# A change to a kernel

A Trainium2 kernel in raw Bass. Each change is traced through the code before it is run; then its result is given, and at the end why.

## The inputs

From the reference program:

~~~python
kernel_name = 'mk_adj_preln_d2_adj_r2_82ae85'
~~~

The reference program's inputs, by name, type and shape:

~~~text
x: float32 [16, 512, 128]
adj: bool [512, 512]
L0_gnn_W_qkv: float32 [128, 384]
L0_gnn_b_qkv: float32 [384]
L0_gnn_W_out: float32 [128, 128]
L0_gnn_b_out: float32 [128]
L1_gnn_Wl: float32 [128, 128]
L1_gnn_Wg: float32 [128, 128]
L1_gnn_Wv: float32 [128, 128]
L1_gnn_Wo: float32 [128, 128]
~~~

## The kernel

This version passes the check below. Parts that the changes do not touch are left out, as marked.

~~~python
from contextlib import ExitStack
import concourse.bass as bass
from concourse import mybir
F32 = mybir.dt.float32
F32R = mybir.dt.float32r
BF16 = mybir.dt.bfloat16
I32 = mybir.dt.int32
ALU = mybir.AluOpType
ACT = mybir.ActivationFunctionType
P = 128
LN_EPS = 1e-5
KERNEL_EPS = 1e-8
W_LOCAL, W_GLOBAL = 0.9, 0.1
BIG = 2.0 ** 100
LEAST_SQUARE = KERNEL_EPS * KERNEL_EPS
Q_PARTS = (0, 0, 0, 1, 1, 2)
K_PARTS = (0, 1, 2, 0, 1, 0)
SLOTS = 32
LAG = 21
MASK_BY_PE = (1, 2, 3)
AT = {
    "hT": (-26,), "q": (-24,), "k": (-22,), "v": (-15,), "max_turn": (16, 32),
# ... lines 23 to 36 left out
FIRST = min(min(at) for at in AT.values())
LAST = max(max(at) for at in AT.values()) + 1
class Signal:
    def __init__(self, sem, per, step):
        self.sem, self.per, self.step = sem, per, step
def reached(engine, signal, batch, nth=None):
    count = (batch * signal.per + (signal.per if nth is None else nth)) * signal.step
    if count > 0:
        engine.wait_ge(signal.sem, count)
def graph_blocks(nc, x, adj, w_qkv, b_qkv, w_out, b_out, w_l, w_g, w_v, w_o, out):
    B, N, D = x.shape
    H = 8
    DH = D // H
    T = N // P
    GROUPS = 2
    HG = H // GROUPS
    ROWS = len(Q_PARTS) * DH
    HALF = SLOTS // GROUPS
    SETS = GROUPS * T
    SCALE = float(DH) ** -0.5
    ZC = 3 * D + 2
# ... lines 58 to 60 left out
    def due(slot, name):
        for nth, at in enumerate(AT[name]):
            batch, rest = divmod(slot - at, SLOTS)
            if rest == 0 and 0 <= batch < B:
                return batch, nth
        return None
    def tile_due(slot, lag):
        batch, u = divmod(slot - lag, SLOTS)
        return (batch, u) if 0 <= batch < B else None
    slots = range(FIRST, LAST + SLOTS * (B - 1))
    with ExitStack() as ctx:
        def sb(name, shape, dt=F32):
            return ctx.enter_context(nc.sbuf_tensor(name, shape, dt))
        def bank(name):
            return ctx.enter_context(nc.psum_tensor(name, [P, 512], F32))
        def signal(name, per=1, step=1):
            return Signal(ctx.enter_context(nc.semaphore(name)), per, step)
        wqkv_sb = sb("wqkv_sb", [P, 3 * D])
# ... lines 79 to 87 left out
        wqk_parts = sb("wqk_parts", [P, 2, 2 * D], F32R)
        wz_parts = sb("wz_parts", [P, 2, 3 * D], F32R)
        ident = sb("ident", [P, P])
        ident_b = sb("ident_b", [P, P], BF16)
        minus_half = sb("minus_half", [P, T])
        degree_floor = sb("degree_floor", [P, 2])
        adj_sb = sb("adj_sb", [P, T, N], adj.dtype)
        mask_add = sb("mask_add", [P, T, N], BF16)
        keep_t = sb("keep_t", [P, T, N], I32)
        bar_t = sb("bar_t", [P, T, N], BF16)
        mask_t = sb("mask_t", [P, T, N], BF16)
# ... lines 99 to 107 left out
        hT = sb("hT", [P, N])
        hT_parts = sb("hT_parts", [P, 2, N], F32R)
        split = sb("split", [P, 2, 3, N], BF16)
        resid = sb("resid", [P, N])
        qk_rows = sb("qk_rows", [P, 2, 2, H, N], BF16)
        v_cols = sb("v_cols", [P, 3, T, H, 32])
        scrap = sb("scrap", [P, 2, N])
# ... lines 115 to 146 left out
        adj_num = adj_rbf
        degree = sb("degree", [P, 2])
        inv_degree = sb("inv_degree", [P, 2])
        half_sum = sb("half_sum", [P, D])
        out_sb = sb("out_sb", [P, T, D])
        split_dram = nc.dram_tensor("split_dram", (2, 3, P, N), BF16, kind="Internal").ap()
        score_bank = [bank("score0"), bank("score1")]
        turned_bank = [bank("turned0"), bank("turned1")]
        pv_bank = bank("pv")
        work_bank = bank("work")
        adj_bank = [bank("adj0"), bank("adj1")]
        s_qkv_loaded = signal("setup_qkv_loaded", 5, 16)
        s_loaded = signal("setup_loaded", 6, 16)
        s_blank = signal("setup_blank")
        s_ident = signal("setup_ident")
        s_ident_b = signal("setup_ident_b")
        s_columns = signal("setup_columns")
        s_consts = signal("setup_consts")
        s_adj_cast = signal("setup_adj_cast")
        s_adj_turned = signal("setup_adj_turned", T)
        s_mask_add = signal("setup_mask_add")
        s_keep = signal("setup_keep")
        s_masks = signal("setup_masks")
        s_opened = signal("setup_opened")
        s_wv_turned = signal("setup_wv_turned")
        s_wv_copied = signal("setup_wv_copied")
        s_wvo = signal("setup_wvo")
        s_wvo_copied = signal("setup_wvo_copied")
        s_wqk_hi = signal("setup_wqk_hi")
        s_wqk_split = signal("setup_wqk_split")
        s_wz_hi = signal("setup_wz_hi")
        s_wz_split = signal("setup_wz_split")
        x_loaded = signal("x_loaded", 1, 16)
        ln_bn = signal("ln_bn")
        ln_moments = signal("ln_moments")
# ... lines 182 to 193 left out
        rest_ready = signal("rest_ready", 2)
        mid_ready = signal("mid_ready", 2)
        lo_ready = signal("lo_ready", 2)
        split_stored = signal("split_stored", 2, 16)
        rows_loaded = [signal(f"rows_loaded{h}", 2 * len(Q_PARTS), 16) for h in range(GROUPS)]
        v_filled = signal("v_filled")
        v_ready = signal("v_ready")
        scores_filled = signal("scores_filled", SLOTS)
# ... lines 202 to 258 left out
        BANK_READ = {
# ... lines 260 to 266 left out
            BANK_READ["cos", t] = (cos_ready, t + 1)
            BANK_READ["rbf", t] = (rbf_arg_ready, t + 1)
            BANK_READ["mix_cos", t] = (out_ready, t + 1)
        def bank_turns(*stages):
            turns = sorted((AT[name][nth] + SLOTS * b, order, name, nth, b)
                           for b in range(B) for order, (name, nth) in enumerate(stages))
            return [turn[2:] for turn in turns]
        work_turns = bank_turns(
            ("max_turn", 0), ("max_turn", 1), ("hT", 0), ("q", 0), ("k", 0), ("v", 0), ("y", 0), ("y", 1),
# ... lines 276 to 280 left out
        def bank_free(engine, turns, batch, name, nth=0):
            place = turns.index((name, nth, batch))
            if place:
                name, nth, batch = turns[place - 1]
                sig, count = BANK_READ[name, nth]
                reached(engine, sig, batch, count)
        block = ctx.enter_context(nc.Block())
        @block.sync
        def _(sp):
            def load_x(batch):
                sp.dma_start(x_sb[:, :, :], x[batch].rearrange("(t p) d -> p t d", p=P)).then_inc(x_loaded.sem, 16)
            load_x(0)
            for dst, src in (
                (wqkv_sb[:, :], w_qkv),
                (bias_q[:, :], b_qkv[0:D].rearrange("(p o) -> p o", o=1)),
                (bias_k[:, :], b_qkv[D:2 * D].rearrange("(p o) -> p o", o=1)),
                (bias_v[:, :], b_qkv[2 * D:3 * D].partition_broadcast(P)),
                (bias_out[:, :], b_out.partition_broadcast(P)),
            ):
                sp.dma_start(dst, src).then_inc(s_qkv_loaded.sem, 16)
            for dst, src in (
                (adj_sb[:, :, :], adj.rearrange("(t p) k -> p t k", p=P)),
                (wout_sb[:, :], w_out),
                (wz_sb[:, 0:D], w_l),
                (wz_sb[:, D:2 * D], w_g),
                (wv_sb[:, :], w_v),
                (wo_sb[:, :], w_o),
            ):
                sp.dma_start(dst, src).then_inc(s_loaded.sem, 16)
            def load_rows(batch, half):
                h0 = half * HG
                reached(sp, split_stored, batch)
                reached(sp, turned_filled, batch - 2, (half + 1) * HALF)
                for which, parts in enumerate((Q_PARTS, K_PARTS)):
                    for block_row, part in enumerate(parts):
                        src = split_dram[which, part, h0 * DH:(h0 + HG) * DH, :]
                        sp.dma_start(
                            qk_rows[block_row * DH:(block_row + 1) * DH, batch % 2, which, h0:h0 + HG, :],
                            src.rearrange("(h f) n -> f h n", f=DH)).then_inc(rows_loaded[half].sem, 16)
            for s in slots:
                if hit := due(s, "max_load"):
                    b, g = hit
# ... lines 323 to 327 left out
                    for part in range(3):
                        sp.dma_start(
                            qk_rows[ROWS + part:ROWS + part + 1, b % 2, 0, g * HG:(g + 1) * HG, :],
                            max_rows[part * HALF:(part + 1) * HALF, g, :]).then_inc(max_loaded[g].sem, 16)
                if hit := due(s, "qk_store"):
                    b, _ = hit
                    reached(sp, rows_loaded[0], b - 1)
                    reached(sp, rows_loaded[1], b - 1)
                    for which in range(2):
                        reached(sp, lo_ready, b, which + 1)
                        reached(sp, hi_ready, b, which + 1)
                        sp.dma_start(split_dram[which].rearrange("c f n -> f c n"),
                                     split[:, which, :, :]).then_inc(split_stored.sem, 16)
                if hit := due(s, "rows"):
                    load_rows(*hit)
                if (hit := due(s, "x_next")) and hit[0] + 1 < B:
# ... lines 344 to 350 left out
                    sp.dma_start(out[b].rearrange("(t p) d -> p t d", p=P),
                                 out_sb[:, :, :]).then_inc(out_stored.sem, 16)
            reached(sp, out_stored, B - 1)
            reached(sp, split_stored, B - 1)
        @block.gpsimd
        def _(pool):
            pool.memset(ident[:, :], 0.0)
            pool.memset(minus_half[:, :], -0.5).then_inc(s_blank.sem, 1)
            pool.wait_ge(s_blank.sem, 1)
            pool.affine_select(out=ident[:, :], in_=ident[:, :], compare_op=ALU.not_equal, fill=1.0, base=0,
                               pattern=[[-1, P]], channel_multiplier=1).then_inc(s_ident.sem, 1)
            pool.wait_ge(s_ident.sem, 1)
            pool.tensor_copy(ident_b[:, :], ident[:, :]).then_inc(s_ident_b.sem, 1)
            pool.memset(degree_floor[:, 0:1], KERNEL_EPS / W_LOCAL)
            pool.memset(degree_floor[:, 1:2], KERNEL_EPS / W_GLOBAL)
            pool.memset(z[:, :, 3 * D:3 * D + 1], 1.0 / W_LOCAL)
            pool.memset(z[:, :, 3 * D + 1:ZC], 1.0 / W_GLOBAL)
            pool.memset(v_cols[:, :, :, :, DH + 1:32], 0.0)
            pool.memset(v_cols[:, :, :, :, DH:DH + 1], 1.0).then_inc(s_columns.sem, 1)
            pool.wait_ge(s_columns.sem, 1)
            pool.memset(qk_rows[ROWS:P, :, 1, :, :], 1.0).then_inc(s_consts.sem, 1)
            pool.wait_ge(s_consts.sem, 1)
            pool.wait_ge(s_qkv_loaded.sem, s_qkv_loaded.per * 16)
            for s in slots:
                if hit := tile_due(s, LAG + 1):
                    b, w = hit
                    if w in by_pool:
                        if (b, w) == (0, by_pool[0]):
                            pool.wait_ge(s_keep.sem, 1)
                        reached(pool, probs_ready, b, w + 1)
                        tile = probs_t[:, w // HG % 4, w % HG, :].bitcast(I32)
                        pool.tensor_tensor(tile, tile, keep_t[:, w // HG % T, :],
                                           ALU.mult).then_inc(probs_masked.sem, 1)
                if s == 4:
                    pool.wait_ge(s_masks.sem, 1)
                    pool.affine_select(out=mask_t[:, :, :], in_=mask_t[:, :, :], compare_op=ALU.not_equal,
                                       fill=0.0, base=0, pattern=[[P, T], [-1, N]],
                                       channel_multiplier=1).then_inc(s_opened.sem, 1)
                if hit := due(s, "ln_rstd"):
# ... lines 390 to 401 left out
                    pool.tensor_tensor(ln_shift[:, :], neg_mean[:, :], rstd[:, :],
                                       ALU.mult).then_inc(ln_shifted.sem, 1)
                for which, name in enumerate(("q_split", "k_split")):
                    if hit := due(s, name):
                        b, _ = hit
                        reached(pool, split_stored, b - 1, which + 1)
                        reached(pool, rest_ready, b, which + 1)
                        pool.tensor_copy(split[:, which, 1, :], resid[:, :]).then_inc(mid_ready.sem, 1)
                        reached(pool, mid_ready, b, which + 1)
                        pool.tensor_tensor(split[:, which, 2, :], resid[:, :], split[:, which, 1, :],
                                           ALU.subtract).then_inc(lo_ready.sem, 1)
                if hit := due(s, "ln2_rstd"):
                    b, _ = hit
# ... lines 415 to 425 left out
                    pool.tensor_tensor(ln2_shift[:, :], neg_mean2[:, :], rstd2[:, :],
                                       ALU.mult).then_inc(ln2_shifted.sem, 1)
                if hit := due(s, "x_biased"):
                    b, _ = hit
                    reached(pool, x_loaded, b)
                    reached(pool, x1_ready, b - 4)
                    pool.tensor_tensor(x_resid[:, b % 4, :, :], x_sb[:, :, :],
                                       bias_out[:, :].unsqueeze(1).broadcast_to([P, T, D]),
                                       ALU.add).then_inc(x_resid_ready.sem, 1)
                if hit := due(s, "z_norms"):
                    b, _ = hit
# ... lines 437 to 448 left out
                    pool.tensor_tensor(zl_unit[:, :, :], z[:, :, 0:D],
                                       inv_norm[:, :].unsqueeze(2).broadcast_to([P, T, D]),
                                       ALU.mult).then_inc(unit_ready.sem, 1)
        @block.tensor
        def _(pe):
            pe.wait_ge(s_ident.sem, 1)
            pe.wait_ge(s_qkv_loaded.sem, s_qkv_loaded.per * 16)
            pe.wait_ge(s_wqk_split.sem, 1)
            def turn_masks():
                pe.wait_ge(s_loaded.sem, s_loaded.per * 16)
                pe.transpose(adj_bank[0][:, 0:D], wv_sb[:, :], ident[:, :]).then_inc(s_wv_turned.sem, 1)
                pe.wait_ge(s_adj_cast.sem, 1)
                for m, dst in enumerate(score_bank + turned_bank):
                    for t in range(T):
                        last = pe.transpose(dst[:, t * P:(t + 1) * P], adj_num[:, t, m * P:(m + 1) * P],
                                            ident[:, :])
                    last.then_inc(s_adj_turned.sem, 1)
                pe.wait_ge(s_wv_copied.sem, 1)
                pe.matmul(adj_bank[1][:, 0:D], wvT_sb[:, :], wo_sb[:, :], start=True,
                          stop=True).then_inc(s_wvo.sem, 1)
                pe.wait_ge(s_ident_b.sem, 1)
                pe.wait_ge(s_consts.sem, 1)
                pe.wait_ge(s_masks.sem, 1)
                pe.wait_ge(s_wz_split.sem, 1)
            def scores(b, u):
                h, t = divmod(u, T)
                if u % HALF == 0:
                    reached(pe, rows_loaded[u // HALF], b)
                reached(pe, max_ready, b, u - 1)
                pe.matmul(score_bank[u % 2][:, :], qk_rows[0:ROWS, b % 2, 0, h, t * P:(t + 1) * P],
                          qk_rows[0:ROWS, b % 2, 1, h, :], start=True, stop=True).then_inc(scores_filled.sem, 1)
            def turned_scores(b, w):
                g, k = divmod(w, HALF)
                j, hl = divmod(k, HG)
                h = g * HG + hl
                if k == 0:
                    reached(pe, max_loaded[g], b)
                reached(pe, probs_ready, b, w - 1)
                if w in by_pe:
                    pe.matmul(turned_bank[w % 2][:, :], ident_b[:, :], bar_t[:, j, :], start=True, stop=False)
                pe.matmul(turned_bank[w % 2][:, :], qk_rows[0:ROWS + 3, b % 2, 1, h, j * P:(j + 1) * P],
                          qk_rows[0:ROWS + 3, b % 2, 0, h, :], start=w not in by_pe,
                          stop=True).then_inc(turned_filled.sem, 1)
# ... lines 492 to 505 left out
            def split_product(dst, left, right):
                for part, (a, c) in enumerate(((0, 0), (0, 1), (1, 0))):
                    last = pe.matmul(dst, left(a), right(c), start=(part == 0), stop=(part == 2))
                return last
            def mix(n, at, adjacency):
                for m in range(T):
                    last = pe.matmul(adj_bank[n % 2][:, at:at + D + 2], adjacency[:, m, n * P:(n + 1) * P],
                                     z[:, m, 2 * D:ZC], start=(m == 0), stop=(m == T - 1))
                return last
            def turn_tiles(src, ready):
                for t in range(T):
                    last = pe.transpose(work_bank[:, t * P:(t + 1) * P], src(t), ident[:, :])
                last.then_inc(ready.sem, 1)
            for s in slots:
                if s == -14:
                    turn_masks()
                if hit := tile_due(s, 0):
                    scores(*hit)
                if hit := tile_due(s, LAG):
# ... lines 525 to 564 left out
                for which, name in enumerate(("q", "k")):
                    if hit := due(s, name):
                        b, _ = hit
                        reached(pe, hT_split, b)
                        bank_free(pe, work_turns, b, name)
                        split_product(work_bank[:, :], lambda a: wqk_parts[:, a, which * D:(which + 1) * D],
                                      lambda c: hT_parts[:, c, :]).then_inc(qk_filled.sem, 1)
                if hit := due(s, "v"):
                    b, _ = hit
# ... lines 574 to 602 left out
                if hit := due(s, "z"):
                    b, t = hit
                    reached(pe, h2T_split, b)
                    bank_free(pe, adj_turns[t % 2], b, "z", t)
                    split_product(adj_bank[t % 2][:, 0:3 * D],
                                  lambda a: h2T_parts[:, a, t * P:(t + 1) * P],
                                  lambda c: wz_parts[:, c, :]).then_inc(z_filled.sem, 1)
                if hit := due(s, "zgT"):
                    b, _ = hit
# ... lines 612 to 623 left out
                    turn_tiles(lambda t: zl_unit[:, t, :], zlT_filled)
        @block.vector
        def _(dve):
            dve.wait_ge(s_qkv_loaded.sem, s_qkv_loaded.per * 16)
            dve.tensor_copy(wqk_parts[:, 0, :], wqkv_sb[:, 0:2 * D]).then_inc(s_wqk_hi.sem, 1)
            dve.wait_ge(s_wqk_hi.sem, 1)
            dve.tensor_tensor(wqk_parts[:, 1, :], wqkv_sb[:, 0:2 * D], wqk_parts[:, 0, :].bitcast(F32),
                              ALU.subtract).then_inc(s_wqk_split.sem, 1)
            def cast_masks():
                dve.wait_ge(s_loaded.sem, s_loaded.per * 16)
                dve.tensor_copy(adj_num[:, :, :], adj_sb[:, :, :]).then_inc(s_adj_cast.sem, 1)
                dve.tensor_scalar(mask_add[:, :, :], adj_sb[:, :, :], BIG, -BIG, ALU.mult,
                                  ALU.add).then_inc(s_mask_add.sem, 1)
                dve.wait_ge(s_wv_turned.sem, 1)
                dve.tensor_copy(wvT_sb[:, :], adj_bank[0][:, 0:D]).then_inc(s_wv_copied.sem, 1)
                for m, src in enumerate(score_bank + turned_bank):
                    dve.wait_ge(s_adj_turned.sem, m + 1)
                    dve.tensor_copy(mask_t[:, m, :], src[:, :])
                    last = dve.tensor_copy(keep_t[:, m, :], src[:, :])
                last.then_inc(s_keep.sem, 1)
                dve.wait_ge(s_keep.sem, 1)
                dve.tensor_scalar(bar_t[:, :, :], mask_t[:, :, :], BIG, -BIG, ALU.mult,
                                  ALU.add).then_inc(s_masks.sem, 1)
                dve.wait_ge(s_wvo.sem, 1)
                dve.tensor_copy(wz_sb[:, 2 * D:3 * D], adj_bank[1][:, 0:D]).then_inc(s_wvo_copied.sem, 1)
                dve.wait_ge(s_wvo_copied.sem, 1)
                dve.tensor_copy(wz_parts[:, 0, :], wz_sb[:, :]).then_inc(s_wz_hi.sem, 1)
                dve.wait_ge(s_wz_hi.sem, 1)
                dve.tensor_tensor(wz_parts[:, 1, :], wz_sb[:, :], wz_parts[:, 0, :].bitcast(F32),
                                  ALU.subtract).then_inc(s_wz_split.sem, 1)
                dve.wait_ge(s_consts.sem, 1)
                dve.wait_ge(s_mask_add.sem, 1)
            def layer_norm_moments(b, src, bn, mv, bn_done, mv_done):
                for t in range(T):
                    last = dve.bn_stats(bn[:, t, :], src(t))
                last.then_inc(bn_done.sem, 1)
                reached(dve, bn_done, b)
                for t in range(T):
                    last = dve.bn_aggr(mv[:, t, :], bn[:, t, :])
                last.then_inc(mv_done.sem, 1)
            for s in slots:
                if s == -14:
                    cast_masks()
                if hit := tile_due(s, 0):
                    b, u = hit
                    reached(dve, scores_filled, b, u + 1)
                    if u % HALF == 0:
# ... lines 671 to 730 left out
                if hit := due(s, "hT_split"):
# ... lines 732 to 735 left out
                    dve.tensor_tensor(hT_parts[:, 1, :], hT[:, :], hT_parts[:, 0, :].bitcast(F32),
                                      ALU.subtract).then_inc(hT_split.sem, 1)
                for which, name in enumerate(("q_rest", "k_rest")):
                    if hit := due(s, name):
                        b, _ = hit
                        reached(dve, qk_filled, b, which + 1)
                        reached(dve, hi_ready, b, which + 1)
                        if which:
                            reached(dve, lo_ready, b, 1)
                        else:
                            reached(dve, lo_ready, b - 1, 2)
                        dve.scalar_tensor_tensor(resid[:, :], work_bank[:, :],
                                                 (bias_q, bias_k)[which][:, 0:1], split[:, which, 0, :],
                                                 ALU.add, ALU.subtract).then_inc(rest_ready.sem, 1)
                if hit := due(s, "v_add"):
                    b, _ = hit
                    if b == 0:
                        dve.wait_ge(s_consts.sem, 1)
                    reached(dve, v_filled, b)
                    reached(dve, pv_filled, b - 3)
                    dve.tensor_tensor(v_cols[:, b % 3, :, :, 0:DH],
                                      work_bank[:, :].rearrange("p (t h c) -> p t h c", t=T, h=H),
                                      bias_v[:, :].rearrange("p (h c) -> p h c", h=H).unsqueeze(1).broadcast_to(
                                          [P, T, H, DH]), ALU.add).then_inc(v_ready.sem, 1)
                if hit := due(s, "y_scale"):
                    b, g = hit
# ... lines 762 to 790 left out
                if hit := due(s, "zlT_lo"):
                    b, _ = hit
                    reached(dve, zlT_hi, b)
                    dve.tensor_tensor(zlT_parts[:, 1, :], work_bank[:, :], zlT_parts[:, 0, :].bitcast(F32),
                                      ALU.subtract).then_inc(zlT_split.sem, 1)
        @block.scalar
        def _(act):
            act.wait_ge(s_qkv_loaded.sem, s_qkv_loaded.per * 16)
            for s in slots:
                if s == -1:
                    act.wait_ge(s_masks.sem, 1)
                if hit := tile_due(s, LAG):
                    b, w = hit
                    k = w // HG
# ... lines 805 to 856 left out
                if hit := due(s, "yT_copy"):
                    b, _ = hit
                    reached(act, yT_filled, b)
                    act.copy(yT[:, :], work_bank[:, :]).then_inc(yT_ready.sem, 1)
                for which, name in enumerate(("q_hi", "k_hi")):
                    if hit := due(s, name):
                        b, _ = hit
                        reached(act, qk_filled, b, which + 1)
                        reached(act, split_stored, b - 1, which + 1)
                        act.activation(split[:, which, 0, :], work_bank[:, :], ACT.Identity,
                                       bias=(bias_q, bias_k)[which][:, 0:1]).then_inc(hi_ready.sem, 1)
                if hit := due(s, "h2T_hi"):
                    b, _ = hit
                    reached(act, h2T_filled, b)
                    act.copy(h2T_parts[:, 0, :], work_bank[:, :]).then_inc(h2T_hi.sem, 1)
                if hit := due(s, "z_copy"):
                    b, t = hit
# ... lines 874 to 898 left out
_INS = ["x", "adj", "L0_gnn_W_qkv", "L0_gnn_b_qkv", "L0_gnn_W_out", "L0_gnn_b_out",
        "L1_gnn_Wl", "L1_gnn_Wg", "L1_gnn_Wv", "L1_gnn_Wo"]
_OUTS = [((16, 512, 128), "float32")]
def kernel(**inputs):
# ... lines 903 to 908 left out
    for name in _INS:
        a = _np.ascontiguousarray(inputs[name])
        arrays[f"in_{name}_dram"] = a
        args.append(nc.dram_tensor(f"in_{name}_dram", a.shape, _mybir.dt.from_np(a.dtype), kind="ExternalInput").ap())
    for i, (shape, dtype) in enumerate(_OUTS):
        dt = _mybir.dt.from_np(_np.dtype(dtype))
        args.append(nc.dram_tensor(f"out_{i}_dram", shape, dt, kind="ExternalOutput").ap())
# ... lines 916 to 920 left out
~~~

## The check

Each version is built for the chip and then run in the instruction-level simulator with its race detector on. The run must end, and the outputs must be finite and agree with the reference within bounds. A version can fail by a data race, a semaphore race, a deadlock, NaN or inf, wrong values, a read of memory that it has not written, or a refusal by the build. The simulator fills memory that was never written with NaN and refuses most reads of bytes that still belong to an earlier tile. The race detector takes semaphore waits and drains, with what follows from them, as order. Queue order serves between TensorE's matmuls and transposes, except in the row-tile case below; on another engine it does not order a compute instruction's write after an earlier compute instruction's read, whatever the distance. It also counts as data races, when nothing orders them, two engines on one PSUM bank and 32-partition quadrant, reads included; two matmuls from different row tiles of one tiling mode into one bank and quadrant; and two Pool instructions in which different Q7 cores both read or both write the same 16 partitions, the cores being counted from each operand's start partition. A wait on an engine's compute instruction covers its earlier compute instructions. Most reads of SBUF or PSUM bytes last written under another tensor's name are refused, padding included.

## Change 1, to the kernel above

~~~diff
--- before.py
+++ after.py
@@ -15,6 +15,8 @@
 LEAST_SQUARE = KERNEL_EPS * KERNEL_EPS
 Q_PARTS = (0, 0, 0, 1, 1, 2)
 K_PARTS = (0, 1, 2, 0, 1, 0)
+Q_RUNS = ((0, 3), (1, 2), (2, 1))
+K_RUNS = (3, 2, 1)
 SLOTS = 32
 LAG = 21
 MASK_BY_PE = (1, 2, 3)
@@ -90,6 +92,8 @@
         ident = sb("ident", [P, P])
         ident_b = sb("ident_b", [P, P], BF16)
         minus_half = sb("minus_half", [P, T])
+        bar_bias = sb("bar_bias", [P, 1])
+        table_warm = sb("table_warm", [P, T])
         degree_floor = sb("degree_floor", [P, 2])
         adj_sb = sb("adj_sb", [P, T, N], adj.dtype)
         mask_add = sb("mask_add", [P, T, N], BF16)
@@ -108,7 +112,7 @@
         hT = sb("hT", [P, N])
         hT_parts = sb("hT_parts", [P, 2, N], F32R)
         split = sb("split", [P, 2, 3, N], BF16)
-        resid = sb("resid", [P, N])
+        resid = sb("resid", [P, 2, N])
         qk_rows = sb("qk_rows", [P, 2, 2, H, N], BF16)
         v_cols = sb("v_cols", [P, 3, T, H, 32])
         scrap = sb("scrap", [P, 2, N])
@@ -149,24 +153,25 @@
         inv_degree = sb("inv_degree", [P, 2])
         half_sum = sb("half_sum", [P, D])
         out_sb = sb("out_sb", [P, T, D])
-        split_dram = nc.dram_tensor("split_dram", (2, 3, P, N), BF16, kind="Internal").ap()
+        split_dram = nc.dram_tensor("split_dram", (2, 3, DH, H, N), BF16, kind="Internal").ap()
         score_bank = [bank("score0"), bank("score1")]
         turned_bank = [bank("turned0"), bank("turned1")]
         pv_bank = bank("pv")
         work_bank = bank("work")
         adj_bank = [bank("adj0"), bank("adj1")]
-        s_qkv_loaded = signal("setup_qkv_loaded", 5, 16)
-        s_loaded = signal("setup_loaded", 6, 16)
+        s_qkv_loaded = signal("setup_qkv_loaded", 3, 16)
+        s_adj_loaded = signal("setup_adj_loaded", 1, 16)
+        s_loaded = signal("setup_loaded", 7, 16)
         s_blank = signal("setup_blank")
         s_ident = signal("setup_ident")
         s_ident_b = signal("setup_ident_b")
-        s_columns = signal("setup_columns")
         s_consts = signal("setup_consts")
+        s_row_ones = signal("setup_row_ones")
         s_adj_cast = signal("setup_adj_cast")
         s_adj_turned = signal("setup_adj_turned", T)
         s_mask_add = signal("setup_mask_add")
         s_keep = signal("setup_keep")
-        s_masks = signal("setup_masks")
+        s_masks = signal("setup_masks", T)
         s_opened = signal("setup_opened")
         s_wv_turned = signal("setup_wv_turned")
         s_wv_copied = signal("setup_wv_copied")
@@ -194,8 +199,10 @@
         rest_ready = signal("rest_ready", 2)
         mid_ready = signal("mid_ready", 2)
         lo_ready = signal("lo_ready", 2)
-        split_stored = signal("split_stored", 2, 16)
-        rows_loaded = [signal(f"rows_loaded{h}", 2 * len(Q_PARTS), 16) for h in range(GROUPS)]
+        first_mid = signal("first_mid")
+        first_lo = signal("first_lo")
+        split_stored = [signal(f"split_stored{which}", 3, 16) for which in range(2)]
+        rows_loaded = [signal(f"rows_loaded{h}", len(Q_RUNS) + len(K_RUNS), 16) for h in range(GROUPS)]
         v_filled = signal("v_filled")
         v_ready = signal("v_ready")
         scores_filled = signal("scores_filled", SLOTS)
@@ -267,9 +274,19 @@
             BANK_READ["cos", t] = (cos_ready, t + 1)
             BANK_READ["rbf", t] = (rbf_arg_ready, t + 1)
             BANK_READ["mix_cos", t] = (out_ready, t + 1)
+        def gpsimd_splits(batch, which):
+            return 2 * batch + which + 1 - (batch > 0)
+        def parts_made(engine, batch, which):
+            if (batch, which) == (0, 1):
+                engine.wait_ge(first_lo.sem, 1)
+            else:
+                engine.wait_ge(lo_ready.sem, gpsimd_splits(batch, which))
+        def qk_bank(batch, which):
+            return pv_bank if (batch, which) == (0, 1) else work_bank
         def bank_turns(*stages):
             turns = sorted((AT[name][nth] + SLOTS * b, order, name, nth, b)
-                           for b in range(B) for order, (name, nth) in enumerate(stages))
+                           for b in range(B) for order, (name, nth) in enumerate(stages)
+                           if (name, b) != ("k", 0))
             return [turn[2:] for turn in turns]
         work_turns = bank_turns(
             ("max_turn", 0), ("max_turn", 1), ("hT", 0), ("q", 0), ("k", 0), ("v", 0), ("y", 0), ("y", 1),
@@ -294,12 +311,12 @@
                 (wqkv_sb[:, :], w_qkv),
                 (bias_q[:, :], b_qkv[0:D].rearrange("(p o) -> p o", o=1)),
                 (bias_k[:, :], b_qkv[D:2 * D].rearrange("(p o) -> p o", o=1)),
+            ):
+                sp.dma_start(dst, src).then_inc(s_qkv_loaded.sem, 16)
+            sp.dma_start(adj_sb[:, :, :], adj.rearrange("(t p) k -> p t k", p=P)).then_inc(s_adj_loaded.sem, 16)
+            for dst, src in (
                 (bias_v[:, :], b_qkv[2 * D:3 * D].partition_broadcast(P)),
                 (bias_out[:, :], b_out.partition_broadcast(P)),
-            ):
-                sp.dma_start(dst, src).then_inc(s_qkv_loaded.sem, 16)
-            for dst, src in (
-                (adj_sb[:, :, :], adj.rearrange("(t p) k -> p t k", p=P)),
                 (wout_sb[:, :], w_out),
                 (wz_sb[:, 0:D], w_l),
                 (wz_sb[:, D:2 * D], w_g),
@@ -309,14 +326,19 @@
                 sp.dma_start(dst, src).then_inc(s_loaded.sem, 16)
             def load_rows(batch, half):
                 h0 = half * HG
-                reached(sp, split_stored, batch)
+                for which in range(2):
+                    reached(sp, split_stored[which], batch)
                 reached(sp, turned_filled, batch - 2, (half + 1) * HALF)
-                for which, parts in enumerate((Q_PARTS, K_PARTS)):
-                    for block_row, part in enumerate(parts):
-                        src = split_dram[which, part, h0 * DH:(h0 + HG) * DH, :]
-                        sp.dma_start(
-                            qk_rows[block_row * DH:(block_row + 1) * DH, batch % 2, which, h0:h0 + HG, :],
-                            src.rearrange("(h f) n -> f h n", f=DH)).then_inc(rows_loaded[half].sem, 16)
+                heads = slice(h0, h0 + HG)
+                at = [0, 0]
+                def load(which, rows, src):
+                    dst = qk_rows[at[which]:at[which] + rows, batch % 2, which, heads, :]
+                    at[which] += rows
+                    sp.dma_start(dst, src).then_inc(rows_loaded[half].sem, 16)
+                for (part, times), parts in zip(Q_RUNS, K_RUNS):
+                    src = split_dram[0, part:part + 1, :, heads, :]
+                    load(0, times * DH, src.broadcast_to([times, DH, HG, N]).rearrange("c f h n -> c f (h n)"))
+                    load(1, parts * DH, split_dram[1, 0:parts, :, heads, :].rearrange("c f h n -> (c f) (h n)"))
             for s in slots:
                 if hit := due(s, "max_load"):
                     b, g = hit
@@ -334,10 +356,11 @@
                     reached(sp, rows_loaded[0], b - 1)
                     reached(sp, rows_loaded[1], b - 1)
                     for which in range(2):
-                        reached(sp, lo_ready, b, which + 1)
                         reached(sp, hi_ready, b, which + 1)
-                        sp.dma_start(split_dram[which].rearrange("c f n -> f c n"),
-                                     split[:, which, :, :]).then_inc(split_stored.sem, 16)
+                        parts_made(sp, b, which)
+                        for part in range(3):
+                            sp.dma_start(split_dram[which, part].rearrange("f h n -> h f n"),
+                                         split[:, which, part, :]).then_inc(split_stored[which].sem, 16)
                 if hit := due(s, "rows"):
                     load_rows(*hit)
                 if (hit := due(s, "x_next")) and hit[0] + 1 < B:
@@ -351,7 +374,8 @@
                     sp.dma_start(out[b].rearrange("(t p) d -> p t d", p=P),
                                  out_sb[:, :, :]).then_inc(out_stored.sem, 16)
             reached(sp, out_stored, B - 1)
-            reached(sp, split_stored, B - 1)
+            for which in range(2):
+                reached(sp, split_stored[which], B - 1)
         @block.gpsimd
         def _(pool):
             pool.memset(ident[:, :], 0.0)
@@ -366,11 +390,8 @@
             pool.memset(z[:, :, 3 * D:3 * D + 1], 1.0 / W_LOCAL)
             pool.memset(z[:, :, 3 * D + 1:ZC], 1.0 / W_GLOBAL)
             pool.memset(v_cols[:, :, :, :, DH + 1:32], 0.0)
-            pool.memset(v_cols[:, :, :, :, DH:DH + 1], 1.0).then_inc(s_columns.sem, 1)
-            pool.wait_ge(s_columns.sem, 1)
-            pool.memset(qk_rows[ROWS:P, :, 1, :, :], 1.0).then_inc(s_consts.sem, 1)
-            pool.wait_ge(s_consts.sem, 1)
-            pool.wait_ge(s_qkv_loaded.sem, s_qkv_loaded.per * 16)
+            pool.memset(v_cols[:, :, :, :, DH:DH + 1], 1.0)
+            pool.memset(bar_bias[:, :], -BIG).then_inc(s_consts.sem, 1)
             for s in slots:
                 if hit := tile_due(s, LAG + 1):
                     b, w = hit
@@ -382,7 +403,7 @@
                         pool.tensor_tensor(tile, tile, keep_t[:, w // HG % T, :],
                                            ALU.mult).then_inc(probs_masked.sem, 1)
                 if s == 4:
-                    pool.wait_ge(s_masks.sem, 1)
+                    pool.wait_ge(s_masks.sem, T)
                     pool.affine_select(out=mask_t[:, :, :], in_=mask_t[:, :, :], compare_op=ALU.not_equal,
                                        fill=0.0, base=0, pattern=[[P, T], [-1, N]],
                                        channel_multiplier=1).then_inc(s_opened.sem, 1)
@@ -404,11 +425,16 @@
                 for which, name in enumerate(("q_split", "k_split")):
                     if hit := due(s, name):
                         b, _ = hit
-                        reached(pool, split_stored, b - 1, which + 1)
+                        if (b, which) == (0, 1):
+                            parts_made(pool, 0, 0)
+                            pool.memset(qk_rows[ROWS:P, :, 1, :, :], 1.0).then_inc(s_row_ones.sem, 1)
+                            pool.wait_ge(s_row_ones.sem, 1)
+                            continue
+                        reached(pool, split_stored[which], b - 1)
                         reached(pool, rest_ready, b, which + 1)
-                        pool.tensor_copy(split[:, which, 1, :], resid[:, :]).then_inc(mid_ready.sem, 1)
-                        reached(pool, mid_ready, b, which + 1)
-                        pool.tensor_tensor(split[:, which, 2, :], resid[:, :], split[:, which, 1, :],
+                        pool.tensor_copy(split[:, which, 1, :], resid[:, which, :]).then_inc(mid_ready.sem, 1)
+                        pool.wait_ge(mid_ready.sem, gpsimd_splits(b, which))
+                        pool.tensor_tensor(split[:, which, 2, :], resid[:, which, :], split[:, which, 1, :],
                                            ALU.subtract).then_inc(lo_ready.sem, 1)
                 if hit := due(s, "ln2_rstd"):
                     b, _ = hit
@@ -427,6 +453,8 @@
                                        ALU.mult).then_inc(ln2_shifted.sem, 1)
                 if hit := due(s, "x_biased"):
                     b, _ = hit
+                    if b == 0:
+                        pool.wait_ge(s_loaded.sem, s_loaded.per * 16)
                     reached(pool, x_loaded, b)
                     reached(pool, x1_ready, b - 4)
                     pool.tensor_tensor(x_resid[:, b % 4, :, :], x_sb[:, :, :],
@@ -452,28 +480,27 @@
         @block.tensor
         def _(pe):
             pe.wait_ge(s_ident.sem, 1)
-            pe.wait_ge(s_qkv_loaded.sem, s_qkv_loaded.per * 16)
-            pe.wait_ge(s_wqk_split.sem, 1)
-            def turn_masks():
+            def turn_masks(blocks):
+                pe.wait_ge(s_adj_cast.sem, 1)
+                for m in blocks:
+                    for t in range(T):
+                        last = pe.transpose((score_bank + turned_bank)[m][:, t * P:(t + 1) * P],
+                                            adj_num[:, t, m * P:(m + 1) * P], ident[:, :])
+                    last.then_inc(s_adj_turned.sem, 1)
+            def fold_weights():
                 pe.wait_ge(s_loaded.sem, s_loaded.per * 16)
                 pe.transpose(adj_bank[0][:, 0:D], wv_sb[:, :], ident[:, :]).then_inc(s_wv_turned.sem, 1)
-                pe.wait_ge(s_adj_cast.sem, 1)
-                for m, dst in enumerate(score_bank + turned_bank):
-                    for t in range(T):
-                        last = pe.transpose(dst[:, t * P:(t + 1) * P], adj_num[:, t, m * P:(m + 1) * P],
-                                            ident[:, :])
-                    last.then_inc(s_adj_turned.sem, 1)
                 pe.wait_ge(s_wv_copied.sem, 1)
                 pe.matmul(adj_bank[1][:, 0:D], wvT_sb[:, :], wo_sb[:, :], start=True,
                           stop=True).then_inc(s_wvo.sem, 1)
                 pe.wait_ge(s_ident_b.sem, 1)
                 pe.wait_ge(s_consts.sem, 1)
-                pe.wait_ge(s_masks.sem, 1)
-                pe.wait_ge(s_wz_split.sem, 1)
             def scores(b, u):
                 h, t = divmod(u, T)
                 if u % HALF == 0:
                     reached(pe, rows_loaded[u // HALF], b)
+                if (b, u) == (0, 0):
+                    pe.wait_ge(s_keep.sem, 1)
                 reached(pe, max_ready, b, u - 1)
                 pe.matmul(score_bank[u % 2][:, :], qk_rows[0:ROWS, b % 2, 0, h, t * P:(t + 1) * P],
                           qk_rows[0:ROWS, b % 2, 1, h, :], start=True, stop=True).then_inc(scores_filled.sem, 1)
@@ -481,6 +508,8 @@
                 g, k = divmod(w, HALF)
                 j, hl = divmod(k, HG)
                 h = g * HG + hl
+                if (b, w) == (0, 0):
+                    pe.wait_ge(s_row_ones.sem, 1)
                 if k == 0:
                     reached(pe, max_loaded[g], b)
                 reached(pe, probs_ready, b, w - 1)
@@ -517,8 +546,12 @@
                     last = pe.transpose(work_bank[:, t * P:(t + 1) * P], src(t), ident[:, :])
                 last.then_inc(ready.sem, 1)
             for s in slots:
-                if s == -14:
-                    turn_masks()
+                if s == AT["q"][0] - 1:
+                    turn_masks(range(0, 2))
+                if s == AT["k"][0] + 1:
+                    turn_masks(range(2, T))
+                if s == AT["v"][0] + 1:
+                    fold_weights()
                 if hit := tile_due(s, 0):
                     scores(*hit)
                 if hit := tile_due(s, LAG):
@@ -566,8 +599,11 @@
                     if hit := due(s, name):
                         b, _ = hit
                         reached(pe, hT_split, b)
-                        bank_free(pe, work_turns, b, name)
-                        split_product(work_bank[:, :], lambda a: wqk_parts[:, a, which * D:(which + 1) * D],
+                        if b == 0:
+                            pe.wait_ge(s_wqk_split.sem, 1)
+                        if (name, b) != ("k", 0):
+                            bank_free(pe, work_turns, b, name)
+                        split_product(qk_bank(b, which)[:, :], lambda a: wqk_parts[:, a, which * D:(which + 1) * D],
                                       lambda c: hT_parts[:, c, :]).then_inc(qk_filled.sem, 1)
                 if hit := due(s, "v"):
                     b, _ = hit
@@ -603,6 +639,8 @@
                 if hit := due(s, "z"):
                     b, t = hit
                     reached(pe, h2T_split, b)
+                    if (b, t) == (0, 0):
+                        pe.wait_ge(s_wz_split.sem, 1)
                     bank_free(pe, adj_turns[t % 2], b, "z", t)
                     split_product(adj_bank[t % 2][:, 0:3 * D],
                                   lambda a: h2T_parts[:, a, t * P:(t + 1) * P],
@@ -624,26 +662,26 @@
                     turn_tiles(lambda t: zl_unit[:, t, :], zlT_filled)
         @block.vector
         def _(dve):
-            dve.wait_ge(s_qkv_loaded.sem, s_qkv_loaded.per * 16)
-            dve.tensor_copy(wqk_parts[:, 0, :], wqkv_sb[:, 0:2 * D]).then_inc(s_wqk_hi.sem, 1)
-            dve.wait_ge(s_wqk_hi.sem, 1)
-            dve.tensor_tensor(wqk_parts[:, 1, :], wqkv_sb[:, 0:2 * D], wqk_parts[:, 0, :].bitcast(F32),
-                              ALU.subtract).then_inc(s_wqk_split.sem, 1)
+            def split_weights():
+                dve.wait_ge(s_qkv_loaded.sem, s_qkv_loaded.per * 16)
+                dve.tensor_copy(wqk_parts[:, 0, :], wqkv_sb[:, 0:2 * D]).then_inc(s_wqk_hi.sem, 1)
+                dve.wait_ge(s_wqk_hi.sem, 1)
+                dve.tensor_tensor(wqk_parts[:, 1, :], wqkv_sb[:, 0:2 * D], wqk_parts[:, 0, :].bitcast(F32),
+                                  ALU.subtract).then_inc(s_wqk_split.sem, 1)
             def cast_masks():
-                dve.wait_ge(s_loaded.sem, s_loaded.per * 16)
+                dve.wait_ge(s_adj_loaded.sem, 16)
                 dve.tensor_copy(adj_num[:, :, :], adj_sb[:, :, :]).then_inc(s_adj_cast.sem, 1)
                 dve.tensor_scalar(mask_add[:, :, :], adj_sb[:, :, :], BIG, -BIG, ALU.mult,
                                   ALU.add).then_inc(s_mask_add.sem, 1)
+            def keep_masks():
+                for m, src in enumerate(score_bank + turned_bank):
+                    dve.wait_ge(s_adj_turned.sem, m + 1)
+                    dve.wait_ge(s_masks.sem, m + 1)
+                    last = dve.tensor_copy(keep_t[:, m, :], src[:, :])
+                last.then_inc(s_keep.sem, 1)
+            def fold_weights():
                 dve.wait_ge(s_wv_turned.sem, 1)
                 dve.tensor_copy(wvT_sb[:, :], adj_bank[0][:, 0:D]).then_inc(s_wv_copied.sem, 1)
-                for m, src in enumerate(score_bank + turned_bank):
-                    dve.wait_ge(s_adj_turned.sem, m + 1)
-                    dve.tensor_copy(mask_t[:, m, :], src[:, :])
-                    last = dve.tensor_copy(keep_t[:, m, :], src[:, :])
-                last.then_inc(s_keep.sem, 1)
-                dve.wait_ge(s_keep.sem, 1)
-                dve.tensor_scalar(bar_t[:, :, :], mask_t[:, :, :], BIG, -BIG, ALU.mult,
-                                  ALU.add).then_inc(s_masks.sem, 1)
                 dve.wait_ge(s_wvo.sem, 1)
                 dve.tensor_copy(wz_sb[:, 2 * D:3 * D], adj_bank[1][:, 0:D]).then_inc(s_wvo_copied.sem, 1)
                 dve.wait_ge(s_wvo_copied.sem, 1)
@@ -651,7 +689,6 @@
                 dve.wait_ge(s_wz_hi.sem, 1)
                 dve.tensor_tensor(wz_parts[:, 1, :], wz_sb[:, :], wz_parts[:, 0, :].bitcast(F32),
                                   ALU.subtract).then_inc(s_wz_split.sem, 1)
-                dve.wait_ge(s_consts.sem, 1)
                 dve.wait_ge(s_mask_add.sem, 1)
             def layer_norm_moments(b, src, bn, mv, bn_done, mv_done):
                 for t in range(T):
@@ -662,8 +699,13 @@
                     last = dve.bn_aggr(mv[:, t, :], bn[:, t, :])
                 last.then_inc(mv_done.sem, 1)
             for s in slots:
-                if s == -14:
+                if s == AT["ln_moments"][0] + 1:
+                    split_weights()
                     cast_masks()
+                if s == AT["k_rest"][0] + 1:
+                    keep_masks()
+                if s == AT["v"][0] + 1:
+                    fold_weights()
                 if hit := tile_due(s, 0):
                     b, u = hit
                     reached(dve, scores_filled, b, u + 1)
@@ -740,17 +782,22 @@
                         b, _ = hit
                         reached(dve, qk_filled, b, which + 1)
                         reached(dve, hi_ready, b, which + 1)
-                        if which:
-                            reached(dve, lo_ready, b, 1)
-                        else:
-                            reached(dve, lo_ready, b - 1, 2)
-                        dve.scalar_tensor_tensor(resid[:, :], work_bank[:, :],
+                        if b:
+                            parts_made(dve, b - 1, which)
+                        dve.scalar_tensor_tensor(resid[:, which, :], qk_bank(b, which)[:, :],
                                                  (bias_q, bias_k)[which][:, 0:1], split[:, which, 0, :],
                                                  ALU.add, ALU.subtract).then_inc(rest_ready.sem, 1)
+                        if (b, which) == (0, 1):
+                            reached(dve, rest_ready, 0, 2)
+                            dve.tensor_copy(split[:, 1, 1, :], resid[:, which, :]).then_inc(first_mid.sem, 1)
+                            reached(dve, first_mid, 0)
+                            dve.tensor_tensor(split[:, 1, 2, :], resid[:, which, :], split[:, 1, 1, :],
+                                              ALU.subtract).then_inc(first_lo.sem, 1)
                 if hit := due(s, "v_add"):
                     b, _ = hit
                     if b == 0:
                         dve.wait_ge(s_consts.sem, 1)
+                        dve.wait_ge(s_loaded.sem, s_loaded.per * 16)
                     reached(dve, v_filled, b)
                     reached(dve, pv_filled, b - 3)
                     dve.tensor_tensor(v_cols[:, b % 3, :, :, 0:DH],
@@ -795,10 +842,18 @@
                                       ALU.subtract).then_inc(zlT_split.sem, 1)
         @block.scalar
         def _(act):
-            act.wait_ge(s_qkv_loaded.sem, s_qkv_loaded.per * 16)
+            act.wait_ge(s_blank.sem, 1)
+            act.activation(table_warm[:, :], minus_half[:, :], ACT.Exp)
+            def cast_masks():
+                act.wait_ge(s_consts.sem, 1)
+                for m, src in enumerate(score_bank + turned_bank):
+                    act.wait_ge(s_adj_turned.sem, m + 1)
+                    act.copy(mask_t[:, m, :], src[:, :])
+                    act.activation(bar_t[:, m, :], src[:, :], ACT.Identity, bias=bar_bias[:, 0:1],
+                                   scale=BIG).then_inc(s_masks.sem, 1)
             for s in slots:
-                if s == -1:
-                    act.wait_ge(s_masks.sem, 1)
+                if s == AT["k_hi"][0] + 1:
+                    cast_masks()
                 if hit := tile_due(s, LAG):
                     b, w = hit
                     k = w // HG
@@ -861,9 +916,11 @@
                 for which, name in enumerate(("q_hi", "k_hi")):
                     if hit := due(s, name):
                         b, _ = hit
+                        if (b, which) == (0, 0):
+                            act.wait_ge(s_qkv_loaded.sem, s_qkv_loaded.per * 16)
                         reached(act, qk_filled, b, which + 1)
-                        reached(act, split_stored, b - 1, which + 1)
-                        act.activation(split[:, which, 0, :], work_bank[:, :], ACT.Identity,
+                        reached(act, split_stored[which], b - 1)
+                        act.activation(split[:, which, 0, :], qk_bank(b, which)[:, :], ACT.Identity,
                                        bias=(bias_q, bias_k)[which][:, 0:1]).then_inc(hi_ready.sem, 1)
                 if hit := due(s, "h2T_hi"):
                     b, _ = hit
~~~

### Trace

1. Hunks, in order.
   - Constants `Q_RUNS`, `K_RUNS`.
   - New SBUF `bar_bias` [P,1] and `table_warm` [P,T]; `resid` gains a `which` axis (+2 KiB).
   - `split_dram` becomes (2,3,16,8,512).
   - Semaphores: `s_qkv_loaded` 3 DMAs, `s_adj_loaded` 1, `s_loaded` 7, `s_row_ones` new, `s_columns` gone, `s_masks` T, `first_mid`/`first_lo` new, `split_stored` per `which` with 3, `rows_loaded` with 6.
   - Helpers `gpsimd_splits`, `parts_made`, `qk_bank`; `bank_turns` drops ("k", 0).
   - SP: load groups, `load_rows`, stores.
   - Pool: memsets, the (0,1) split, the `s_loaded` wait.
   - PE: `turn_masks` in two pieces, `fold_weights`, moved waits.
   - DVE: `split_weights`, `cast_masks`, `keep_masks`, `fold_weights`, first k split.
   - ACT: table warm-up, `cast_masks`, the `s_qkv_loaded` wait.

2. Do the load counts match? `s_qkv_loaded` gets wqkv, bias_q, bias_k = 3. `s_loaded` gets bias_v, bias_out, wout, w_l, w_g, w_v, w_o = 7. The waits ask for 48, 16 and 112, the full totals, so no partial count is used.

3. Who lost a wait?
   - PE no longer waits for `s_qkv_loaded`. At q, b = 0 it waits for `s_wqk_split`, which DVE raises after `dve.wait_ge(s_qkv_loaded.sem, ...)`; k and v come later on PE, so wqkv_sb is covered.
   - ACT reads bias_q/bias_k only after its wait at (0,0).
   - Pool reads bias_out in "x_biased" after the new `s_loaded` wait.
   - DVE reads bias_v after the new wait in "v_add", and wz_sb after `s_wv_turned`, before which PE waited for `s_loaded`.
   - DVE's `s_consts` is in "v_add", ACT's in `cast_masks`, PE's in `fold_weights`.
   Each visible reader stays covered.

4. Is the DRAM layout right? Partition p of split is h*16+f. The store takes `split[:, which, part, :]` as [128,512] into "f h n -> h f n", whose walk is h, f, n: p = 16h+f goes to [f,h,:]. Half 0 loads heads 0..3. Q runs: part 0 three times to rows 0..47, part 1 twice to 48..79, part 2 once to 80..95, which is `Q_PARTS`. K runs: parts 0,1,2 to 0..47, 0,1 to 48..79, 0 to 80..95, which is `K_PARTS`. `(c f)` merges because c steps 16*8*512 = 16 times f's step, and `(h n)` because h steps 512. Values agree.

5. Shapes: the Q source is [3,16,2048] against a destination [48,4,512]; K is [48,2048] against [48,4,512]; the store is [8,16,512] against [128,512]. Element counts agree (98304 and 65536), and the order is row-major on both sides. The SBUF side takes its partition from dim 0, stepping one row, so the Trainium skill's warning about later partition steps does not apply to the pattern as written. Whether the builder takes these unequal shapes is not shown by the printed lines; this stays a residual risk, not a finding.

6. DMA counts. `rows_loaded` for batch b reaches 96(b+1). Batch b+1 loads come after its store, before which SP waited for both halves of batch b, so no later DMA can fill an earlier count. `split_stored[which]` is 48(b+1), and SP waits for it in `load_rows` before the next store. Overwriting split_dram also follows the waits for batch b's loads.

7. Split counts. Pool skips (0,1). `gpsimd_splits`: (0,0) gives 1, (1,0) gives 2+0+1-1 = 2, (1,1) 3, (2,0) 4, (15,1) 31. Pool's increments are 1 + 2 per later batch, so 31 at the end. Both `mid_ready` and `lo_ready` follow this. SP at (0,1) waits for `first_lo`, which follows `first_mid` and `rest_ready` 2 on DVE, each with a wait between write and read.

8. Reuse of resid and split. DVE at b ≥ 1 does `parts_made(dve, b - 1, which)`: (1,0) waits for lo_ready 1, (1,1) for first_lo, (2,1) for lo_ready 3. Pool's last read of the same plane is thereby past. ACT and Pool rewrite split only after `split_stored[which]` of b-1 (b = 0 gives count 0, no wait, rightly), and the store followed every reader of that split.

9. Could pv_bank collide? PE writes k(0) there at slot -22; ACT reads after qk_filled 2; DVE reads after hi_ready 2. The first real pv use on PE follows scores(0,0), which waited for rows_loaded, whose DMAs followed SP's wait for first_lo, raised by DVE after its read. Ordered. In work_bank, v(0) now follows q(0) in the turns. The "q" entry of BANK_READ is left out; rest_ready keeps its two increments per batch.

10. Mask banks. PE transposes m = 0,1 at -25 and m = 2,3 at -21. ACT waits m+1, reads twice, and raises s_masks m+1; DVE waits for that before its own read, so two engines never share a bank. scores(0,0) waits for s_keep, which stands after all four DVE reads and so after all ACT reads; the turned banks come later on PE. That wait also carries bar_t and mask_t to PE. ACT's Identity gives BIG*1-BIG = 0 and BIG*0-BIG = -BIG, exact. The [P,1] bias was written before s_consts.

11. Does a cycle exist? PE at -25 needs DVE's cast, which needs only DMAs after slot ln_moments. PE q needs hT_split and s_wqk_split, both DVE. k(0) needs no bank. PE -21 needs nothing from the masks' readers. ACT's cast follows k_hi; DVE k_rest needs hi_ready, raised before that cast. keep_masks waits for ACT. At -14 PE and DVE alternate s_wv_turned, s_wv_copied, s_wvo. Before that, PE's v needs DVE's q_rest, much earlier. z(0,0) waits for s_wz_split, which covers DVE's reads of both adj banks. No cycle.

12. Pool neighbours. `memset(qk_rows[ROWS:P, ...])` starts at partition 96, so its cores differ from those of full tiles. Before it stands `parts_made(pool, 0, 0)`, a wait on Pool's own q split that covers all earlier Pool work; after it `pool.wait_ge(s_row_ones.sem, 1)`. Only an instruction between q_split and k_split, such as "x_biased", would stay open; those AT entries are left out. PE waits for `s_row_ones` before turned_scores(0,0). The `continue` ends only the inner loop's last trip.

13. Warm-up: ACT reads minus_half after s_blank, whose increment is on that memset; table_warm has no reader.

14. Forecast: no fault follows from the printed lines. The riskiest new access is k(0) in pv_bank, closed by SP's `engine.wait_ge(first_lo.sem, 1)` ahead of the rows that PE needs. What remains open is DMA shape matching and unseen AT slots. A pass is expected.

Verdict before the run: it passes the check (chance of passing: 77 in 100).

### Result

The version passed the check.

## Why change 1 passed

A near version failed with a data race:

~~~text
RaceCondition: Serialization hazard (Pool instruction with Q7 core 6 writing SBUF partitions 96-111 then Pool instruction with Q7 core 0 writing SBUF partitions 96-111): the earlier instruction is Pool instruction #22 and engine Pool is only synchronized with Pool instructions through #21 when the current instruction issues; two Q7 cores both reading, or both writing, the same 16 SBUF partitions at the same time can corrupt data and hang the Pool engine (seen on trn2 hardware). Make the Pool engine wait for the earlier instruction's completion before it issues the current one.
Earlier instruction:
[cut]
~~~

From that version to this one:

~~~diff
--- before.py
+++ after.py
@@ -427,5 +427,7 @@
                         b, _ = hit
                         if (b, which) == (0, 1):
+                            parts_made(pool, 0, 0)
                             pool.memset(qk_rows[ROWS:P, :, 1, :, :], 1.0).then_inc(s_row_ones.sem, 1)
+                            pool.wait_ge(s_row_ones.sem, 1)
                             continue
                         reached(pool, split_stored[which], b - 1)
~~~

The rule comes from the message and the check's text: two Pool instructions in which different Q7 cores both write the same 16 partitions must be ordered by a wait or an explicit drain, with cores counted from each operand's start partition.

`pool.memset(qk_rows[ROWS:P, :, 1, :, :], 1.0)` starts at partition 96, so core 0 writes 96-111. A full tile starting at 0 has core 6 writing there.

The change moves this memset out of setup, where the `s_columns` and `s_consts` waits enclosed it, into the slot loop behind the first q split. That split ends in `tensor_tensor(split[:, which, 2, :], ...)`, whose `lo_ready` increment Pool itself did not wait for. The near version's "#22 ... synchronized ... through #21" fits: the earlier wait on `mid_ready` covers the copy, and the subtract is likely #22; the cut message does not name the pair.

`parts_made(pool, 0, 0)` waits for `lo_ready` 1 and covers it and everything before. `pool.wait_ge(s_row_ones.sem, 1)` does the same for the next full tile against the memset; that second pair alone was not run. The skill page on GPSIMD likewise says consecutive Pool instructions are no barrier between Q7 cores.

On a chip. No chip run of this version is shown, and a pass in the simulator leaves that open.

The trace in hindsight. The forecast was right. Step 12 decided it: it saw that the memset's cores differ from those of full tiles and named both waits. Recomputed: loads 3, 1 and 7; 98304 and 65536 elements; `rows_loaded` 96 and `split_stored` 48 per batch; `gpsimd_splits` 1, 2, 3, 4, 31. Step 14 ranked k(0) in `pv_bank` above the Pool memset, though the near version broke at a Pool pair. The pass settles the DMA shapes doubted in step 5 and, for the checker, the instructions between the splits in step 12. Step 9 on the first pv use, step 11 on v waiting for q_rest, and step 12 on "x_biased" rested partly on left-out lines.

To carry over. When a Pool instruction on a partial partition range moves from fenced setup into a loop beside full-tile Pool work, count its Q7 cores from its own start partition and look for a Pool wait on the completion of the instruction before it and on its own before the next.
